# A change to a kernel

A Trainium2 kernel in raw Bass. Each change is traced through the code before it is run; then its result is given, and at the end why.

## The inputs

From the reference program:

~~~python
kernel_name = 'mk_dlrm_tower_d1_rec_r8_2623c5'
~~~

The reference program's inputs, by name, type and shape:

~~~text
dense_ctx: float32 [512, 16]
ids: int32 [512, 40]
tbl_0: float32 [125000, 64]
tbl_1: float32 [12500, 64]
tbl_2: float32 [1000, 64]
tbl_3: float32 [1000, 64]
tbl_4: float32 [1000, 64]
tbl_5: float32 [125000, 64]
tbl_6: float32 [1250, 64]
tbl_7: float32 [12500, 64]
tbl_8: float32 [1250, 64]
tbl_9: float32 [12500, 64]
tbl_10: float32 [12500, 64]
tbl_11: float32 [125000, 64]
tbl_12: float32 [1000, 64]
tbl_13: float32 [12500, 64]
tbl_14: float32 [1250, 64]
tbl_15: float32 [12500, 64]
tbl_16: float32 [1250, 64]
tbl_17: float32 [1000, 64]
tbl_18: float32 [1250, 64]
tbl_19: float32 [1250, 64]
tbl_20: float32 [1250, 64]
tbl_21: float32 [1250, 64]
tbl_22: float32 [1250, 64]
tbl_23: float32 [1250, 64]
tbl_24: float32 [1000, 64]
tbl_25: float32 [1250, 64]
tbl_26: float32 [12500, 64]
tbl_27: float32 [1000, 64]
tbl_28: float32 [1000, 64]
tbl_29: float32 [1000, 64]
tbl_30: float32 [1250, 64]
tbl_31: float32 [1250, 64]
tbl_32: float32 [1000, 64]
tbl_33: float32 [1000, 64]
tbl_34: float32 [1000, 64]
tbl_35: float32 [1000, 64]
tbl_36: float32 [1000, 64]
tbl_37: float32 [1000, 64]
tbl_38: float32 [1250, 64]
tbl_39: float32 [1250, 64]
W_top1: float32 [796, 512]
b_top1: float32 [512]
W_top2: float32 [512, 256]
b_top2: float32 [256]
W_top3: float32 [256, 1]
L0_rec_W: float32 [780, 64, 64]
~~~

## The kernel

This version passes the check below.

~~~python
from contextlib import ExitStack
import concourse.bass as bass
from concourse import mybir
F32 = mybir.dt.float32
I32 = mybir.dt.int32
ALU = mybir.AluOpType
ACT = mybir.ActivationFunctionType
ROWS = 128
BANK = 512
FIELDS = 40
DIM = 64
BATCH = 512
DENSE = 16
CHUNKS = BATCH // ROWS
UNITS = FIELDS // 2
QUAD = 32
ROUND = 4
DUO_SLOTS = 3
PROD_ROUNDS = 4
PROD_SLOTS = PROD_ROUNDS * ROUND
LAG = 2
GATHER_SLOTS = 4
W_SLOTS = 8
PAIRED = 12
QUADS = (UNITS - PAIRED) // 2
BLOCK_ROUNDS = QUAD // 4
DENSE_AT = 104
GATHERS_A_ROUND = 2
def pair_index(i, j):
    return i * FIELDS - i * (i + 1) // 2 + (j - i - 1)
HOT_FIELDS = [2, 3, 4, 12]
HOT_UNITS = len(HOT_FIELDS) // 2
LANES = 125
HOT_SLOTS = 3
FIELD_ORDER = HOT_FIELDS + [f for f in range(FIELDS) if f not in HOT_FIELDS]
def fields_of(u):
    return FIELD_ORDER[2 * u], FIELD_ORDER[2 * u + 1]
class Plan:
    def __init__(self):
        pairs = []
        for u in range(PAIRED):
            pairs += [("pair", k, u) for k in range(u)]
            if u % 2:
                pairs.append(("own", u - 1, u))
        assert len(pairs) % ROUND == 0
        self.rounds = [pairs[i:i + ROUND] for i in range(0, len(pairs), ROUND)]
        self.quad_start = []
        inside = []
        for c in range(QUADS):
            u = PAIRED + 2 * c
            self.quad_start.append(len(self.rounds))
            inside += [("pair", u, u + 1), ("own", u, u + 1)]
            if len(inside) == ROUND:
                self.rounds.append(inside)
                inside = []
            for k in range(0, u, 2):
                self.rounds.append([("low", k, c), ("low", k + 1, c), ("high", k, c), ("high", k + 1, c)])
        assert not inside
        self.duos = [d for r in self.rounds for d in r]
        self.blocks = -(-len(self.rounds) // BLOCK_ROUNDS)
        self.tail_rows = 4 * (len(self.rounds) - BLOCK_ROUNDS * (self.blocks - 1))
        self.first_shared = self.quad_start[1] - 2
        left = CHUNKS * 2 * (UNITS - PAIRED - 4)
        self.added = []
        for r in range(self.first_shared, len(self.rounds)):
            left -= GATHERS_A_ROUND
            if self.is_quad(r) and (left <= 0 or r % 2 == 0):
                self.added.append(r)
    def is_quad(self, r):
        return self.rounds[r][0][0] == "low"
    def first_round(self, u):
        if u >= PAIRED:
            return self.quad_start[(u - PAIRED) // 2]
        return next(d for d, duo in enumerate(self.duos) if u in duo[1:]) // ROUND
    def transposed_at(self, u):
        if u >= PAIRED:
            return ROUND * (self.first_round(u) - 2 + u % 2)
        return next(d for d, duo in enumerate(self.duos) if u in duo[1:])
    def tile_pairs(self, d, half):
        kind, k, c = self.duos[d]
        if kind == "own":
            a, b = fields_of(c if half else k)
            return ((b, a, slice(0, DIM)), None) if half else (None, (a, b, slice(0, DIM)))
        i = fields_of(k)[half]
        if kind == "pair":
            return tuple((i, j, slice(0, DIM)) for j in fields_of(c))
        part = slice(0, DIM // 2) if kind == "low" else slice(DIM // 2, DIM)
        u = PAIRED + 2 * c
        return tuple((i, j, part) for j in fields_of(u) + fields_of(u + 1))
    def place(self, d, half):
        r, n = divmod(d, ROUND)
        row = 4 * (r % BLOCK_ROUNDS)
        if not self.is_quad(r):
            row += 2 * (n // 2)
        return r // BLOCK_ROUNDS, 2 * (n % 2) + half, row
def dlrm_tower(nc, ids, hot_ids, lane_rows, tables, w1_in, w2_in, head_in, dense_in, w_in, identity, selector, out):
    plan = Plan()
    NBLK = plan.blocks
    H1 = w1_in.shape[2]
    H2 = w2_in.shape[2]
    M1, M2 = H1 // ROWS, H2 // ROWS
    TAIL_K = DENSE_AT + DENSE
    with ExitStack() as ctx:
        def sb(name, shape, dt=F32):
            return ctx.enter_context(nc.sbuf_tensor(name, shape, dt))
        def psum(name, shape):
            return ctx.enter_context(nc.psum_tensor(name, shape, F32))
        def sem(name):
            return ctx.enter_context(nc.semaphore(name))
        ids_sb = sb("ids_sb", [ROWS, CHUNKS, FIELDS], I32)
        ident = sb("ident", [ROWS, ROWS])
        select = sb("select", [ROWS, 2, 2 * QUAD])
        per_lane = lane_rows.shape[1]
        hot_ids_sb = sb("hot_ids_sb", [LANES, HOT_UNITS, 2, BATCH], I32)
        lane_rows_sb = sb("lane_rows_sb", [LANES, per_lane])
        hot_tables = sb("hot_tables", [LANES, HOT_UNITS, 2, per_lane * DIM])
        hot = sb("hot", [LANES, HOT_SLOTS, 2, BATCH])
        gathered = sb("gathered", [ROWS, GATHER_SLOTS, CHUNKS, 2 * DIM])
        x = sb("x", [ROWS, UNITS, BATCH])
        x_quad = sb("x_quad", [ROWS, 2 * QUADS, BATCH])
        w = sb("w", [ROWS, W_SLOTS, ROUND, ROWS])
        prod = sb("prod", [ROWS, PROD_SLOTS, 2, BATCH])
        zT = sb("zT", [ROWS, NBLK, BATCH])
        w1 = sb("w1", [ROWS, NBLK, H1])
        w2 = sb("w2", [ROWS, M1, H2])
        head = sb("head", [ROWS, M1 + 2 * M2])
        y_row = sb("y_row", [1, BATCH])
        h1 = [prod[:, m // 2, m % 2, :] for m in range(M1)]
        h2 = [prod[:, M1 // 2 + m // 2, m % 2, :] for m in range(M2)]
        b1, b2, w3 = head[:, 0:M1], head[:, M1:M1 + M2], head[:, M1 + M2:M1 + 2 * M2]
        y_ps = psum("y_ps", [ROWS, DUO_SLOTS, 2, BANK])
        z_ps = psum("z_ps", [ROWS, BANK])
        t_ps = psum("t_ps", [ROWS, BANK])
        h1_ps = [t_ps[:, :], y_ps[:, 0, 0, :], y_ps[:, 0, 1, :], y_ps[:, 1, 0, :]]
        h2_ps = [y_ps[:, 1, 1, :], y_ps[:, 2, 0, :]]
        out_ps = y_ps[0:1, 2, 1, :]
        assert M1 == len(h1_ps) and M2 == len(h2_ps)
        ids_loaded = sem("ids_loaded")
        ident_loaded = sem("ident_loaded")
        select_loaded = sem("select_loaded")
        head_loaded = sem("head_loaded")
        w1_loaded = sem("w1_loaded")
        dense_loaded = sem("dense_loaded")
        lane_rows_loaded = sem("lane_rows_loaded")
        hot_ids_loaded = [sem(f"hot_ids_loaded{u}") for u in range(HOT_UNITS)]
        hot_tables_loaded = [sem(f"hot_tables_loaded{u}") for u in range(HOT_UNITS)]
        hot_ready = sem("hot_ready")
        hot_used = sem("hot_used")
        w_loaded = [sem(f"w_loaded{s}") for s in range(W_SLOTS)]
        unit_gathered = [sem(f"unit_gathered{s}") for s in range(GATHER_SLOTS)]
        unit_transposed = sem("unit_transposed")
        x_ready = sem("x_ready")
        quad_ready = sem("quad_ready")
        y_ready = sem("y_ready")
        prod_ready = sem("prod_ready")
        added = sem("added")
        summed = sem("summed")
        z_saved = sem("z_saved")
        tail_saved = sem("tail_saved")
        h1_summed = sem("h1_summed")
        h1_ready = sem("h1_ready")
        h2_summed = sem("h2_summed")
        h2_ready = sem("h2_ready")
        out_summed = sem("out_summed")
        out_ready = sem("out_ready")
        out_stored = sem("out_stored")
        block = ctx.enter_context(nc.Block())
        @block.sync
        def _(sp):
            sp.dma_start(ids_sb[:, :, :], ids).then_inc(ids_loaded, 16)
            for u in range(HOT_UNITS):
                sp.dma_start(hot_ids_sb[:, u, :, :],
                             hot_ids[u:u + 1, :, :].broadcast_to([LANES, 2, BATCH])).then_inc(hot_ids_loaded[u], 16)
            sp.dma_start(ident[:, :], identity).then_inc(ident_loaded, 16)
            for r in range(len(plan.rounds)):
                slot = r % W_SLOTS
                if r == 2:
                    sp.wait_ge(x_ready, 1)
                if r >= W_SLOTS:
                    sp.wait_ge(y_ready, ROUND * (r - W_SLOTS + 1))
                sp.dma_start(w[:, slot, :, :], w_in[:, ROUND * r:ROUND * (r + 1), :]).then_inc(w_loaded[slot], 16)
            sp.wait_ge(out_ready, 1)
            sp.dma_start(out.rearrange("b o -> o b"), y_row[:, :]).then_inc(out_stored, 16)
            sp.wait_ge(out_stored, 16)
        @block.gpsimd
        def _(pool):
            pool.wait_ge(ids_loaded, 16)
            def gather(g):
                u, part = divmod(g, 2 * CHUNKS)
                s, c = divmod(part, CHUNKS)
                f = fields_of(u)[s]
                slot = u % GATHER_SLOTS
                if part == 0 and u > HOT_UNITS:
                    before = (u - 1 - HOT_UNITS) // GATHER_SLOTS + 1
                    pool.wait_ge(unit_gathered[(u - 1) % GATHER_SLOTS], 16 * 2 * CHUNKS * before)
                if part == 0 and u >= HOT_UNITS + GATHER_SLOTS:
                    pool.wait_ge(unit_transposed, u - HOT_UNITS - GATHER_SLOTS + 1)
                nc.gpsimd.indirect_dma_start(
                    gathered[:, slot, c, s * DIM:(s + 1) * DIM], None, tables[f][:, :],
                    bass.IndirectOffsetOnAxis(ap=ids_sb[:, c, f:f + 1], axis=0),
                ).then_inc(unit_gathered[slot], 16)
            gathers = 2 * CHUNKS * UNITS
            g = 2 * CHUNKS * HOT_UNITS
            while g < 2 * CHUNKS * (PAIRED + 4):
                gather(g)
                g += 1
            for r in range(plan.first_shared, len(plan.rounds)):
                for _ in range(GATHERS_A_ROUND):
                    if g < gathers:
                        gather(g)
                        g += 1
                if r in plan.added:
                    for n in range(2):
                        low = (ROUND * r + n) % PROD_SLOTS
                        high = low + 2
                        pool.wait_ge(prod_ready, ROUND * r + n + 3)
                        nc.gpsimd.tensor_tensor(prod[:, low, :, :], prod[:, low, :, :], prod[:, high, :, :],
                                                ALU.add).then_inc(added, 1)
        @block.scalar
        def _(act):
            act.dma_start(lane_rows_sb[:, :], lane_rows).then_inc(lane_rows_loaded, 16)
            for u in range(HOT_UNITS):
                for s, f in enumerate(fields_of(u)):
                    act.dma_start(hot_tables[:, u, s, :],
                                  tables[f].rearrange("(p q) e -> p (q e)", q=per_lane)).then_inc(
                                      hot_tables_loaded[u], 16)
            act.dma_start(select[:, :, :], selector).then_inc(select_loaded, 16)
            act.dma_start(head[:, :], head_in).then_inc(head_loaded, 16)
            act.dma_start(zT[DENSE_AT:TAIL_K, NBLK - 1, :], dense_in).then_inc(dense_loaded, 16)
            def save_x(u):
                if u < HOT_UNITS:
                    act.wait_ge(hot_used, per_lane * (u + 1))
                else:
                    act.wait_ge(unit_transposed, u - HOT_UNITS + 1)
                nc.scalar.copy(x[:, u, :], t_ps[:, :]).then_inc(x_ready, 1)
                if u >= PAIRED:
                    act.wait_ge(x_ready, u + 1)
                    for s in range(2):
                        for h in range(2):
                            n = 2 * (u % 2) + s
                            last = nc.scalar.copy(x_quad[n * QUAD:(n + 1) * QUAD, u - PAIRED - u % 2 + h, :],
                                                  x[s * DIM + h * QUAD:s * DIM + (h + 1) * QUAD, u, :])
                    last.then_inc(quad_ready, 1)
            def save_z(b):
                act.wait_ge(summed, BLOCK_ROUNDS * (b + 1))
                nc.scalar.copy(zT[:, b, :], z_ps[:, :]).then_inc(z_saved, 1)
            for r in range(len(plan.rounds)):
                for d in range(ROUND * r, ROUND * (r + 1)):
                    for u in range(UNITS):
                        if plan.transposed_at(u) == d:
                            save_x(u)
                if r == 12:
                    act.dma_start(w1[:, :, :], w1_in).then_inc(w1_loaded, 16)
                    act.dma_start(w2[:, :, :], w2_in).then_inc(w1_loaded, 16)
                if (r - LAG) % BLOCK_ROUNDS == BLOCK_ROUNDS - 1 and r >= LAG:
                    save_z((r - LAG) // BLOCK_ROUNDS)
            act.wait_ge(summed, len(plan.rounds))
            nc.scalar.copy(zT[0:3 * QUAD, NBLK - 1, :], z_ps[0:3 * QUAD, :]).then_inc(z_saved, 1)
            act.wait_ge(head_loaded, 16)
            for m in range(M1):
                act.wait_ge(h1_summed, m + 1)
                nc.scalar.activation(h1[m], h1_ps[m], ACT.Relu, bias=b1[:, m:m + 1]).then_inc(h1_ready, 1)
            for m in range(M2):
                act.wait_ge(h2_summed, m + 1)
                nc.scalar.activation(h2[m], h2_ps[m], ACT.Relu, bias=b2[:, m:m + 1]).then_inc(h2_ready, 1)
            act.wait_ge(out_summed, 1)
            nc.scalar.copy(y_row[:, :], out_ps).then_inc(out_ready, 1)
        @block.vector
        def _(dve):
            dve.wait_ge(lane_rows_loaded, 16)
            for u in range(HOT_UNITS):
                dve.wait_ge(hot_ids_loaded[u], 16)
                for q in range(per_lane):
                    n = per_lane * u + q
                    if n >= HOT_SLOTS:
                        dve.wait_ge(hot_used, n - HOT_SLOTS + 1)
                    nc.vector.tensor_scalar(hot[:, n % HOT_SLOTS, :, :], hot_ids_sb[:, u, :, :],
                                            lane_rows_sb[:, q:q + 1], None, ALU.is_equal).then_inc(hot_ready, 1)
            have = {"x": 0, "quads": 0}
            for d, (kind, k, c) in enumerate(plan.duos):
                r = d // ROUND
                if kind in ("low", "high"):
                    if c >= have["quads"]:
                        have["quads"] = c + 1
                        dve.wait_ge(quad_ready, 2 * have["quads"])
                    n = 2 * c if kind == "low" else 2 * c + 1
                    factor = x_quad[:, n:n + 1, :].broadcast_to([ROWS, 2, BATCH])
                else:
                    if c >= have["x"]:
                        have["x"] = c + 1
                        dve.wait_ge(x_ready, have["x"])
                    if kind == "own":
                        factor = x[:, k:k + 2, :]
                    else:
                        factor = x[:, c:c + 1, :].broadcast_to([ROWS, 2, BATCH])
                dve.wait_ge(y_ready, d + 1)
                if d % ROUND == 0 and r >= PROD_ROUNDS:
                    dve.wait_ge(summed, r - PROD_ROUNDS + 1)
                nc.vector.tensor_tensor(prod[:, d % PROD_SLOTS, :, :], y_ps[:, d % DUO_SLOTS, :, :], factor,
                                        ALU.mult).then_inc(prod_ready, 1)
            dve.wait_ge(summed, len(plan.rounds))
            nc.vector.tensor_copy(zT[3 * QUAD:3 * QUAD + plan.tail_rows, NBLK - 1, :],
                                  z_ps[3 * QUAD:3 * QUAD + plan.tail_rows, :]).then_inc(tail_saved, 1)
        @block.tensor
        def _(pe):
            def pick_unit(u):
                pe.wait_ge(hot_tables_loaded[u], 32)
                if u:
                    pe.wait_ge(x_ready, u)
                for q in range(per_lane):
                    n = per_lane * u + q
                    pe.wait_ge(hot_ready, n + 1)
                    for s in range(2):
                        last = nc.tensor.matmul(t_ps[s * DIM:(s + 1) * DIM, :],
                                                hot_tables[:, u, s, q * DIM:(q + 1) * DIM],
                                                hot[:, n % HOT_SLOTS, s, :], start=q == 0, stop=q == per_lane - 1)
                    last.then_inc(hot_used, 1)
            def transpose_unit(u):
                turn = (u - HOT_UNITS) // GATHER_SLOTS + 1
                pe.wait_ge(unit_gathered[u % GATHER_SLOTS], 16 * 2 * CHUNKS * turn)
                pe.wait_ge(x_ready, u)
                for c in range(CHUNKS):
                    last = nc.tensor.transpose(t_ps[:, c * ROWS:(c + 1) * ROWS],
                                               gathered[:, u % GATHER_SLOTS, c, :], ident[:, :])
                last.then_inc(unit_transposed, 1)
            have = {"x": 0}
            def interact(d):
                kind, k, c = plan.duos[d]
                r = d // ROUND
                if d % ROUND == 0:
                    pe.wait_ge(w_loaded[r % W_SLOTS], 16 * (r // W_SLOTS + 1))
                need = (c if kind == "own" else k) + 1
                if need > have["x"]:
                    pe.wait_ge(x_ready, need)
                    have["x"] = need
                if d >= DUO_SLOTS:
                    pe.wait_ge(prod_ready, d - DUO_SLOTS + 1)
                for half in range(2):
                    rows = slice(half * DIM, half * DIM + DIM)
                    u = k + half if kind == "own" else k
                    last = nc.tensor.matmul(y_ps[:, d % DUO_SLOTS, half, :], w[rows, r % W_SLOTS, d % ROUND, :],
                                            x[rows, u, :], start=True, stop=True)
                last.then_inc(y_ready, 1)
            def sum_round(r):
                b, _, row = plan.place(ROUND * r, 0)
                quad = plan.is_quad(r)
                if row == 0 and b:
                    pe.wait_ge(z_saved, b)
                closes = row == QUAD - 4 or r == len(plan.rounds) - 1
                if r in plan.added:
                    pe.wait_ge(added, 2 * (plan.added.index(r) + 1))
                    duos = range(ROUND * r, ROUND * r + 2)
                else:
                    pe.wait_ge(prod_ready, ROUND * (r + 1))
                    duos = range(ROUND * r, ROUND * (r + 1))
                for d in duos:
                    for half in range(2):
                        _, q, row = plan.place(d, half)
                        last = nc.tensor.matmul(z_ps[q * QUAD:(q + 1) * QUAD, :],
                                                select[:, 1 if quad else 0, QUAD - row:2 * QUAD - row],
                                                prod[:, d % PROD_SLOTS, half, :],
                                                start=(r % BLOCK_ROUNDS == 0 and d < ROUND * r + 2),
                                                stop=closes and d >= duos[-1] - 1)
                last.then_inc(summed, 1)
            def layer1(m, blocks):
                for b in blocks:
                    rows = slice(0, TAIL_K if b == NBLK - 1 else ROWS)
                    last = nc.tensor.matmul(h1_ps[m], w1[rows, b, m * ROWS:(m + 1) * ROWS], zT[rows, b, :],
                                            start=(b == 0), stop=(b == NBLK - 1))
                return last
            pe.wait_ge(ident_loaded, 16)
            for r in range(len(plan.rounds)):
                for d in range(ROUND * r, ROUND * (r + 1)):
                    for u in range(UNITS):
                        if plan.transposed_at(u) == d:
                            if u < HOT_UNITS:
                                pick_unit(u)
                            else:
                                transpose_unit(u)
                    interact(d)
                if r == LAG:
                    pe.wait_ge(select_loaded, 16)
                if r >= LAG:
                    sum_round(r - LAG)
            sum_round(len(plan.rounds) - LAG)
            pe.wait_ge(w1_loaded, 32)
            pe.wait_ge(z_saved, NBLK - 1)
            layer1(0, range(NBLK - 1))
            for r in range(len(plan.rounds) - LAG + 1, len(plan.rounds)):
                sum_round(r)
            for m in range(1, M1):
                layer1(m, range(NBLK - 1))
            pe.wait_ge(dense_loaded, 16)
            pe.wait_ge(z_saved, NBLK)
            pe.wait_ge(tail_saved, 1)
            for m in range(M1):
                layer1(m, [NBLK - 1]).then_inc(h1_summed, 1)
            for m in range(M2):
                for k in range(M1):
                    if m == 0:
                        pe.wait_ge(h1_ready, k + 1)
                    last = nc.tensor.matmul(h2_ps[m], w2[:, k, m * ROWS:(m + 1) * ROWS], h1[k],
                                            start=(k == 0), stop=(k == M1 - 1))
                last.then_inc(h2_summed, 1)
            pe.wait_ge(head_loaded, 16)
            for k in range(M2):
                pe.wait_ge(h2_ready, k + 1)
                last = nc.tensor.matmul(out_ps, w3[:, k:k + 1], h2[k], start=(k == 0), stop=(k == M2 - 1))
            last.then_inc(out_summed, 1)
def kernel(**inputs):
    import numpy as np
    import concourse.bacc as bacc
    from concourse.bass_utils import run_bass_kernel_spmd
    plan = Plan()
    identity = np.eye(ROWS, dtype=np.float32)
    selector = np.zeros((ROWS, 2, 2 * QUAD), np.float32)
    for e in range(ROWS):
        selector[e, 0, QUAD + e // DIM] = 1.0
        selector[e, 1, QUAD + e // QUAD] = 1.0
    W = np.asarray(inputs["L0_rec_W"])
    w_rows = np.zeros((ROWS, len(plan.duos), ROWS), np.float32)
    W_top1 = np.asarray(inputs["W_top1"])
    w1_rows = np.zeros((ROWS, plan.blocks, W_top1.shape[1]), np.float32)
    for d in range(len(plan.duos)):
        for half in range(2):
            b, q, row = plan.place(d, half)
            for side, pair in enumerate(plan.tile_pairs(d, half)):
                if pair is None:
                    continue
                i, j, part = pair
                p = pair_index(min(i, j), max(i, j))
                n = part.stop - part.start
                w_rows[half * DIM:(half + 1) * DIM, d, side * n:(side + 1) * n] = (W[p] if i < j else W[p].T)[:, part]
                w1_rows[q * QUAD + row + side, b] = W_top1[p]
    pairs = FIELDS * (FIELDS - 1) // 2
    w1_rows[DENSE_AT:DENSE_AT + DENSE, plan.blocks - 1] = W_top1[pairs:]
    def by_rows(a):
        a = np.asarray(a)
        return a.reshape(-1, ROWS, a.shape[-1] if a.ndim > 1 else 1).transpose(1, 0, 2)
    w2_rows = by_rows(inputs["W_top2"])
    head = np.concatenate([by_rows(inputs[n])[:, :, 0] for n in ("b_top1", "b_top2", "W_top3")], axis=1)
    nc = bacc.Bacc("TRN2", target_bir_lowering=False, num_devices=1)
    arrays = {}
    def given(name, array):
        array = np.ascontiguousarray(array)
        arrays[name] = array
        return nc.dram_tensor(name, array.shape, mybir.dt.from_np(array.dtype), kind="ExternalInput").ap()
    hot_rows = inputs[f"tbl_{HOT_FIELDS[0]}"].shape[0]
    lane_rows = np.arange(hot_rows, dtype=np.float32).reshape(LANES, -1)
    hot_ids = np.asarray(inputs["ids"])[:, HOT_FIELDS].T.reshape(HOT_UNITS, 2, BATCH)
    tables = [given(f"in_tbl_{f}", inputs[f"tbl_{f}"]) for f in range(FIELDS)]
    ids = given("ids_rows", np.asarray(inputs["ids"]).reshape(CHUNKS, ROWS, FIELDS).transpose(1, 0, 2))
    out = nc.dram_tensor("out_0", (BATCH, 1), F32, kind="ExternalOutput").ap()
    dlrm_tower(nc, ids, given("hot_ids", hot_ids), given("lane_rows", lane_rows), tables, given("w1_rows", w1_rows), given("w2_rows", w2_rows), given("head_rows", head),
               given("dense_rows", np.asarray(inputs["dense_ctx"]).T), given("w_rows", w_rows),
               given("identity", identity), given("selector", selector), out)
    r = run_bass_kernel_spmd(nc, [arrays], core_ids=[0])
    return r.results[0]["out_0"]
~~~

## The check

Each version is built for the chip and then run in the instruction-level simulator with its race detector on. The run must end, and the outputs must be finite and agree with the reference within bounds. A version can fail by a data race, a semaphore race, a deadlock, NaN or inf, wrong values, a read of memory that it has not written, or a refusal by the build. The simulator fills memory that was never written with NaN and refuses most reads of bytes that still belong to an earlier tile.

## Change 1, to the kernel above

~~~diff
--- before.py
+++ after.py
@@ -40,16 +40,20 @@
         pairs = []
         for u in range(PAIRED):
             pairs += [("pair", k, u) for k in range(u)]
-            if u % 2:
-                pairs.append(("own", u - 1, u))
-        assert len(pairs) % ROUND == 0
-        self.rounds = [pairs[i:i + ROUND] for i in range(0, len(pairs), ROUND)]
+            if u % 4 == 3:
+                pairs.append(("four", u - 3, u))
+        full = len(pairs) // ROUND
+        self.rounds = [pairs[i * ROUND:(i + 1) * ROUND] for i in range(full)]
         self.quad_start = []
-        inside = []
+        inside = pairs[full * ROUND:]
         for c in range(QUADS):
             u = PAIRED + 2 * c
             self.quad_start.append(len(self.rounds))
-            inside += [("pair", u, u + 1), ("own", u, u + 1)]
+            inside.append(("pair", u, u + 1))
+            if c == QUADS - 1:
+                inside += [("own", u - 2, u - 1), ("own", u, u + 1)]
+            elif u % 4 == 2 and u + 2 < UNITS:
+                inside.append(("four", u - 2, u + 1))
             if len(inside) == ROUND:
                 self.rounds.append(inside)
                 inside = []
@@ -81,6 +85,9 @@
         if kind == "own":
             a, b = fields_of(c if half else k)
             return ((b, a, slice(0, DIM)), None) if half else (None, (a, b, slice(0, DIM)))
+        if kind == "four":
+            upper, lower = fields_of(k + 2 * half), fields_of(k + 2 * half + 1)
+            return (lower[1], lower[0], slice(0, DIM)), (upper[0], upper[1], slice(0, DIM))
         i = fields_of(k)[half]
         if kind == "pair":
             return tuple((i, j, slice(0, DIM)) for j in fields_of(c))
@@ -254,6 +261,8 @@
                     act.dma_start(w2[:, :, :], w2_in).then_inc(w1_loaded, 16)
                 if (r - LAG) % BLOCK_ROUNDS == BLOCK_ROUNDS - 1 and r >= LAG:
                     save_z((r - LAG) // BLOCK_ROUNDS)
+            if (len(plan.rounds) - LAG) // BLOCK_ROUNDS < NBLK - 1:
+                save_z(NBLK - 2)
             act.wait_ge(summed, len(plan.rounds))
             nc.scalar.copy(zT[0:3 * QUAD, NBLK - 1, :], z_ps[0:3 * QUAD, :]).then_inc(z_saved, 1)
             act.wait_ge(head_loaded, 16)
@@ -291,11 +300,17 @@
                         dve.wait_ge(x_ready, have["x"])
                     if kind == "own":
                         factor = x[:, k:k + 2, :]
-                    else:
+                    elif kind == "pair":
                         factor = x[:, c:c + 1, :].broadcast_to([ROWS, 2, BATCH])
                 dve.wait_ge(y_ready, d + 1)
                 if d % ROUND == 0 and r >= PROD_ROUNDS:
                     dve.wait_ge(summed, r - PROD_ROUNDS + 1)
+                if kind == "four":
+                    nc.vector.tensor_tensor(prod[0:DIM, d % PROD_SLOTS, :, :], y_ps[0:DIM, d % DUO_SLOTS, :, :],
+                                            x[0:DIM, k + 1:k + 4:2, :], ALU.mult)
+                    nc.vector.tensor_tensor(prod[DIM:ROWS, d % PROD_SLOTS, :, :], y_ps[DIM:ROWS, d % DUO_SLOTS, :, :],
+                                            x[DIM:ROWS, k:k + 3:2, :], ALU.mult).then_inc(prod_ready, 1)
+                    continue
                 nc.vector.tensor_tensor(prod[:, d % PROD_SLOTS, :, :], y_ps[:, d % DUO_SLOTS, :, :], factor,
                                         ALU.mult).then_inc(prod_ready, 1)
             dve.wait_ge(summed, len(plan.rounds))
@@ -329,12 +344,22 @@
                 r = d // ROUND
                 if d % ROUND == 0:
                     pe.wait_ge(w_loaded[r % W_SLOTS], 16 * (r // W_SLOTS + 1))
-                need = (c if kind == "own" else k) + 1
+                need = (c if kind in ("own", "four") else k) + 1
                 if need > have["x"]:
                     pe.wait_ge(x_ready, need)
                     have["x"] = need
                 if d >= DUO_SLOTS:
                     pe.wait_ge(prod_ready, d - DUO_SLOTS + 1)
+                if kind == "four":
+                    for half in range(2):
+                        for side in range(2):
+                            rows = slice((1 - side) * DIM, (2 - side) * DIM)
+                            last = nc.tensor.matmul(
+                                y_ps[side * DIM:(side + 1) * DIM, d % DUO_SLOTS, half, :],
+                                w[rows, r % W_SLOTS, d % ROUND, half * DIM:(half + 1) * DIM],
+                                x[rows, k + 2 * half + 1 - side, :], start=True, stop=True)
+                    last.then_inc(y_ready, 1)
+                    return
                 for half in range(2):
                     rows = slice(half * DIM, half * DIM + DIM)
                     u = k + half if kind == "own" else k
@@ -430,7 +455,8 @@
                 i, j, part = pair
                 p = pair_index(min(i, j), max(i, j))
                 n = part.stop - part.start
-                w_rows[half * DIM:(half + 1) * DIM, d, side * n:(side + 1) * n] = (W[p] if i < j else W[p].T)[:, part]
+                rows, at = (1 - side, half) if plan.duos[d][0] == "four" else (half, side)
+                w_rows[rows * DIM:(rows + 1) * DIM, d, at * n:(at + 1) * n] = (W[p] if i < j else W[p].T)[:, part]
                 w1_rows[q * QUAD + row + side, b] = W_top1[p]
     pairs = FIELDS * (FIELDS - 1) // 2
     w1_rows[DENSE_AT:DENSE_AT + DENSE, plan.blocks - 1] = W_top1[pairs:]
~~~

### Trace

**Step 1. The diff, in order.**
- Plan: the six `own` duos of the first twelve units become three `four` duos, and leftover pairs spill into `inside`. The round list, `quad_start`, `blocks` and `tail_rows` all change.
- `tile_pairs`: a mapping for `four`.
- ScalarE: an extra `save_z(NBLK - 2)` after its loop, touching `z_ps`, `zT` and `z_saved`.
- VectorE: `four` becomes two half-partition multiplies into `prod`, with one `prod_ready` increment.
- TensorE: `four` becomes four 64x64 matmuls into one `y_ps` slot, with one `y_ready` increment.
- Host: `w_rows` placement for `four`.

**Step 2. The new round list.** Units 0 to 11 give 66 `pair` duos and fours at u = 3, 7, 11, so 69. `full = 17`, and `inside` starts as `[four(8,11)]`.
- c=0: `quad_start` 17, `inside` grows to 2, six quad rounds 17 to 22.
- c=1: `quad_start` 23; `pair(14,15)` and `four(12,15)` make four, so round 23 is mixed; quad rounds 24 to 30.
- c=2: `quad_start` 31, `inside = [pair(16,17)]`, rounds 31 to 38.
- c=3: `quad_start` 39; `pair(18,19)`, `own(16,17)`, `own(18,19)` fill round 39; rounds 40 to 48.

The total is 49 rounds (196 duos), where the old plan had 18+6+1+7+8+1+9 = 50. `inside` ends empty, so the assert holds. `blocks` is ceil(49/8) = 7, as before. `tail_rows = 4 * (49 - 48) = 4`, where it was 8.

**Step 3. Is the arithmetic of a `four` right?** For half h, side 0 contracts x rows 64:128 of unit k+2h+1, that is `lower[1]`, with w rows 64:128, columns h*64. The host writes `rows, at = (1 - side, half)`, the same place. The output lands in partitions 0:64 and is multiplied by `x[0:DIM, k + 1:k + 4:2, :]`, which is `lower[0]`. Side 1 contracts `upper[0]` and multiplies by `x[DIM:ROWS, k:k + 3:2, :]`, `upper[1]`. The selector sums partitions 0:64 to `row` and 64:128 to `row + 1`, and `tile_pairs` returns the sides in that order. Values agree.

**Step 4. Can the two row tiles of a `four` collide in PSUM?** Side 0 is row tile 64 writing partitions 0:64; side 1 is row tile 0 writing 64:128 of the same bank. The Trainium skill's PSUM page reports the measured collision of row tiles for one bank and one quadrant; these are different quadrants, though its quoted vendor guide is stricter about row tiles in one bank. A hardware risk remains open here; it is not certain on the printed evidence. `start=True` clears bits only for the quadrants written, so neither side harms the other.

**Step 5. Is the first VectorE half covered by the increment on the second?** The first multiply has no `then_inc`. The second starts in quadrant 2 for its inputs and its output, after an instruction in quadrant 0. By the VectorE page's held rule, such an instruction starts only after every earlier Vector instruction has finished. The second's completion therefore covers the first. Both operands of each half start in the same quadrant, and only one is from PSUM. For x, `four` uses `c` = 3, 7, 11 or 15 in `dve.wait_ge(x_ready, have["x"])`, and TensorE needs `c + 1` as well.

**Step 6. Does the moved schedule deadlock?** For u >= 12, `transposed_at` becomes 60, 64 (units 12, 13), 84, 88, 116, 120, 148, 152. Unit 11 is first used at d = 57, so ascending order in `t_ps` holds. Unit 15 at d = 88 precedes `four(12,15)` at d = 95. `first_shared` is 21; units 16 to 19 are gathered over rounds 21 to 36. Unit 16 is transposed in round 29 after its gathers end at pool's r = 24; unit 17 in round 30 after 28; units 18 and 19 in rounds 37 and 38 after 36. GpSimd's adds in between wait on earlier products only. No cycle appears.

**Step 7. Is block 5 saved?** ScalarE's loop ends at r = 48, where r - LAG = 46, so its last in-loop save is b = 4 at r = 41. The added test gives (49 - 2) // 8 = 5 < 6, so `save_z(5)` runs and waits `summed >= 48`. TensorE has summed rounds 0 to 46 in its loop and 47 in `sum_round(len(plan.rounds) - LAG)`, then waits `z_saved >= 6`. The increment comes from that save, so the wait is met. `sum_round(48)` then waits for the same 6 before restarting `z_ps`. This hunk is consistent.

**Step 8. Who writes `zT[:, 6, :]`, the last block?** Three writers exist.
- `zT[0:3 * QUAD, NBLK - 1, :]` by ScalarE: partitions 0 to 95.
- `zT[3 * QUAD:3 * QUAD + plan.tail_rows, NBLK - 1, :]` by VectorE: with `tail_rows` 4, partitions 96 to 99. It was 96 to 103.
- `zT[DENSE_AT:TAIL_K, NBLK - 1, :]` by DMA: `DENSE_AT` is still 104, so partitions 104 to 119.

Partitions 100 to 103 have no writer. `save_z` reaches only b = 0 to 5. Does anything read them? `rows = slice(0, TAIL_K if b == NBLK - 1 else ROWS)` gives 0:120 for b = 6, and `layer1(m, [NBLK - 1])` passes `zT[rows, b, :]` as the moving operand. The read covers partitions 100 to 103 across all 512 columns.

**Step 9. Do zero weights protect it?** `w1_rows` is zero in rows 100 to 103 of block 6, since round 48 fills rows 0 to 3 of each quadrant only. Those bytes of `zT` hold NaN in the simulator, and zero times NaN is NaN. The contraction would spread it to every output of layer 1. In the old plan 96 + 8 = 104 met `DENSE_AT` exactly; the new round count breaks that equality, and no line fills the gap.

**Step 10. Remaining places.** `h1` and `h2` reuse prod slots 0 to 2, written after all sums. If round 48 is in `plan.added`, its second add waits `prod_ready` 4*48 + 4 = 196, so all products are finished before layer 1 overwrites `y_ps`. These hold.

**Step 11. Weighing.** The schedule, the `four` algebra and the extra save stand. The row-tile question of step 4 is only possible. The read of `zT[100:104, 6, :]` by the last `layer1` is certain on every schedule: those bytes are never written, and the NaN in them would follow into the output. The forecast is a failure by a read of unwritten memory, with NaN as its consequence.

Verdict before the run: it reads memory that it has not written, or goes out of bounds (chance of passing: 4 in 100).

### Result

The version read memory that it had not written, or went out of bounds.

~~~text
RuntimeError: Attempt to read data for sbuf tensor zT (id: 18) accessed memory that's partially uninitialized
~~~

## Trying a fix

Steps 8 and 9 found this. The message's `zT` is the moving operand of the last `layer1`; "partially uninitialized" fits partitions 100 to 103 of block 6. Moving the dense rows to 96 + 4 = 100 closes the gap in the load, the weights and `TAIL_K` together.

~~~diff
--- before.py
+++ after.py
@@ -25,5 +25,5 @@
 QUADS = (UNITS - PAIRED) // 2
 BLOCK_ROUNDS = QUAD // 4
-DENSE_AT = 104
+DENSE_AT = 100
 GATHERS_A_ROUND = 2
 def pair_index(i, j):
~~~

VectorE then writes partitions 96 to 99, the dense load 100 to 115, and `TAIL_K` is 116, so the last block is read only where it is written. The host places the dense weights by the same constant, and round 48 uses no weight row above 99. The load now starts at partition 100, disjoint from both copies. The remaining risk is a later fault in the last layers or in the `four` values, which the stop concealed; the trace supports both. Chance of passing: 93 in 100.

The patched version passed the check.

The run confirms that the patched version passes the check, under the simulator only, not on a chip. The patch cures the fault: the last block now has a writer for every row that is read. It gives up no overlap and no part of the change. `DENSE_AT` remains a constant that fits `tail_rows` of 4; deriving it as `3 * QUAD + plan.tail_rows` wherever it is used would also mend this and follow the plan as long as `tail_rows` is at most 16, since the dense rows must end by partition 128.

## Why change 1 failed

The deciding rule is the check's refusal of a read of bytes never written. Before the change the 50 rounds left two in the last block, so VectorE's tail copy had 8 rows and 96 + 8 met `DENSE_AT` exactly. That equality was all that protected the read.

On a chip the `w1_rows` in the gap are zero, so finite leftovers would be harmless and a leftover NaN or inf would turn the layer 1 sums of its batch column into NaN.

The trace in hindsight. The forecast was right. Step 8 decided it, from the `tail_rows` of step 2. One clause of step 1 is false: it says that `blocks` changes, but it is 7 before and after, as step 2 counts. The failing run bears out the read of step 8. The NaN that steps 9 and 11 foresee was not run, since the simulator stopped at the read. Step 4's doubt about two row tiles in one bank stays open for a chip: the new `DENSE_AT` does not touch those matmuls, so the patched version has them, and its simulator pass settles nothing there. Step 5 rests on the held rule, which the Trainium skill gives as a model.

To carry over. When a change alters the number of rounds or tiles, recompute every size derived from it, and check that the writers of a shared buffer still meet fixed offsets such as `DENSE_AT` with no gap under the widest read; zero weights do not excuse a gap.
